# A change to a kernel

A Trainium2 kernel in Tile. Each change is traced through the code before it is run; then its result is given, and at the end why.

## The inputs

The reference program's inputs, by name, type and shape:

~~~text
x: float32 [32, 512, 64]
adj: float32 [512, 512]
L0_gnn_weight_self: float32 [64, 64]
L0_gnn_weight_neighbor: float32 [64, 64]
L0_gnn_bias: float32 [64]
L1_gnn_net_params: float32 [8192]
L2_gnn_W: float32 [64, 64]
L2_gnn_a: float32 [128]
L3_gnn_Wh: float32 [8, 64, 128]
L3_gnn_bh: float32 [8, 128]
L3_gnn_W_out: float32 [1024, 64]
L3_gnn_b_out: float32 [64]
~~~

## The kernel

This version passes the check below. Parts that the changes do not touch are left out, as marked.

~~~python
from contextlib import ExitStack
import concourse.bass as bass
import concourse.tile as tile
from concourse import mybir
from concourse.masks import make_identity
from concourse._compat import with_exitstack
F32 = mybir.dt.float32
AF = mybir.ActivationFunctionType
OP = mybir.AluOpType
AX = mybir.AxisListType
PSUM = bass.MemoryType.PSUM
P = 128
# ... lines 13 to 34 left out
):
    nc = tc.nc
    B, N, F = x.shape
    C = N // P
    H, _, D = w_heads.shape
    G = min(8, B)
    NG = B // G
    F2 = 2 * F
    const = ctx.enter_context(tc.tile_pool(name="const", bufs=1))
    xpool = ctx.enter_context(tc.tile_pool(name="xpool", bufs=1))
    tiny = ctx.enter_context(tc.tile_pool(name="tiny", bufs=4))
    ident = const.tile([P, P], F32, name="ident")
    make_identity(nc, ident)
    eps = const.tile([P, 1], F32, name="eps")
    nc.vector.memset(eps, LN_EPS)
    warm = tiny.tile([P, 1], F32, name="warm")
    nc.scalar.activation(warm, eps, AF.Sqrt)
    early = ctx.enter_context(tc.tile_pool(name="early", bufs=1))
    setup_ctx = ExitStack()
    setup = setup_ctx.enter_context(tc.tile_pool(name="setup", bufs=1))
    adj_p = setup.tile([P, C, C, P], F32, name="adj_p")
    adj_raw = setup.tile([P, C, N], F32, name="adj_raw")
    xs = [xpool.tile([P, G, C, F], F32, name=f"x{g}") for g in range(NG)]
    def load_x(g, k, step):
        nc.sync.dma_start(
            xs[g][:, k : k + step],
            x[g * G + k : g * G + k + step].rearrange("b (p c) f -> p b c f", c=C),
        )
    load_x(0, 0, 2)
    nc.sync.dma_start(adj_raw, adj.rearrange("(p c) m -> p c m", c=C))
    load_x(0, 2, 2)
    def load_blockdiag(src, name):
        t = setup.tile([P, F2], F32, name=name)
# ... lines 68 to 71 left out
    ws2 = load_blockdiag(w_self, "ws2")
    wn2 = load_blockdiag(w_nbr, "wn2")
    net = net_params.rearrange("(l f g) -> l f g", f=F, g=F)
    wl2 = [load_blockdiag(net[i], f"wl2_{i}") for i in range(net.shape[0])]
# ... lines 76 to 82 left out
    bias0_b = load_row(bias0, "bias0_b")
# ... lines 84 to 86 left out
    for k in range(2):
        rows = slice(k * F, (k + 1) * F)
        nc.gpsimd.dma_start(a12[rows, :], a_gat.rearrange("(o f) -> f o", f=F))
        nc.gpsimd.dma_start(b_out2[rows, :], b_out.rearrange("(f o) -> f o", o=1))
        nc.sync.dma_start(wh_sb[rows], w_heads.rearrange("h f d -> f h d"))
    for k in range(4, G, 2):
        load_x(0, k, 2)
    for g in range(1, NG):
        load_x(g, 0, G)
    wo_sb = const.tile([P, H, F], F32, name="wo_sb")
# ... lines 97 to 107 stand in the diff
    adj_f = adj_p.rearrange("p c k q -> p c (k q)")
    flow_neg = const.tile([P, C, N], F32, name="flow_neg")
    BC = B * C
    least = const.tile([P, BC + 1], F32, name="least")
    sound = const.tile([P, 2 + 2 * C], F32, name="sound")
    unsound = const.tile([1, 1], F32, name="unsound")
    least_out = const.tile([P, B // 2], F32, name="least_out")
    E_MAX = 5.0
    def masks():
        nc.vector.tensor_scalar(flow_neg, adj_f, 0.0, FLOW_NEG, op0=OP.is_equal, op1=OP.mult)
    root_d = const.tile([P, C], F32, name="root_d")
    urow = const.tile([P, N], F32, name="urow")
    def scales():
        own = tiny.tile([P, C], F32, name="own_edge")
# ... lines 122 to 129 left out
        root = tiny.tile([P, C], F32, name="root")
# ... lines 131 to 137 left out
        ps = acc("urow_ps", [P, N])
# ... lines 139 to 145 left out
    def judge_rows(c):
# ... lines 147 to 158 left out
    def halves(k):
        return slice(k * F, (k + 1) * F)
    def row_pair(name):
        return early.tile([P, 2, N], F32, name=name, tag="row", bufs=H + 3)
    acc_of = []
    def acc(name, shape):
        return acc_of[0].tile(shape, F32, name=name, tag=acc_of[1])
    def judge():
        own = tiny.tile([P, 1], F32, name="own")
        nc.vector.tensor_reduce(own, sound, AX.X, OP.min)
        ps = acc("own_ps", [1, P])
        nc.tensor.transpose(ps, own, ident)
        nc.vector.tensor_reduce(unsound, ps, AX.X, OP.min)
        nc.vector.tensor_scalar(unsound, unsound, 0.0, None, op0=OP.is_equal)
    def order_adj():
        for c in range(C):
            (nc.vector.tensor_copy if c % 2 == 0 else nc.scalar.copy)(
                adj_p[:, c], adj_raw[:, c].rearrange("p (q k) -> p k q", k=C)
            )
    def transpose_adj(ps):
        for k in range(C):
            pt = ps.tile([P, N], F32, name="pt", tag="ps")
            for c in range(C):
                nc.tensor.transpose(pt[:, c * P : (c + 1) * P], adj_p[:, c, k, :], ident)
            nc.scalar.copy(adj_t[:, k, :], pt)
# ... lines 184 to 197 stand in the diff
        pz = acc("size_ps", [P, 2])
        nc.tensor.matmul(pz, lhsT=wa1, rhs=size, start=True, stop=True)
        nc.vector.tensor_scalar(
            sound[:, :2], pz, 2 * E_MAX, None, op0=OP.is_le
        )
        nc.vector.tensor_scalar(wa1, wa1, wa[:, 0:1], None, op0=OP.mult)
    def flow_weights():
        whT = early.tile([P, H, 2, F], F32, name="whT", tag="row", bufs=H + 3)
# ... lines 206 to 227 left out
    def pair_transpose(ps_pool, sb_tile, h, tag, evac, ps_tag="ps"):
        pt = ps_pool.tile([P, N], F32, name=f"{tag}_ps", tag=ps_tag)
        for c in range(C):
            nc.tensor.transpose(pt[:, c * P : (c + 1) * P], h[:, c], ident)
        t = sb_tile(tag)
        evac(t, pt)
        return t
# ... lines 235 to 239 left out
    for rec in recs:
# ... lines 241 to 243 left out
    class Pair:
# ... lines 245 to 263 left out
        def scores(self, r):
            pass
        def soft(self, r, mid):
# ... lines 267 to 270 left out
            def exp(k):
                nc.scalar.activation(
                    self.p[:, k, r, :], ns[:, k], AF.Exp,
                    bias=self.negmax[:, k, r : r + 1], scale=-1.0,
# ... lines 275 to 285 left out
        def scores(self, r):
            g, x = self.terms()
            ps = ps_s.tile([P, 2, N], F32, name="s_ps")
            self.s_ps[r] = ps
            for k in range(2):
                nc.tensor.matmul(
                    ps[:, k], lhsT=g[halves(k), r * P : (r + 1) * P], rhs=x[halves(k), :],
                    start=True, stop=True,
                )
# ... lines 295 to 309 left out
        def values(self, j):
            pt = self.pts.pop(j)
            if j == 0:
                self.av = ps_v.tile([P, N], F32, name="av")
            for k in range(2):
                nc.tensor.matmul(
                    self.av[halves(k), :], lhsT=self.v(k, j), rhs=pt[k],
                    start=(j == 0), stop=(j == C - 1),
                )
        def recips(self):
            rec = recs[0]
# ... lines 321 to 346 left out
    class Heads(Pair):
        hn = {}
        hs = {}
        hx = {}
        cat = {}
        def __init__(self, b, i):
            self.b, self.i = b, i
            self.s_ps = {}
        def prep_late(self, step):
            b = self.b
            if step == -2 and self.i == 0:
                mean, rstd = (t[:, b % 2, :, None].to_broadcast([P, C, F]) for t in flow_stats[b // 2])
# ... lines 359 to 366 left out
                hs = early.tile([P, C, 2, F], F32, name="hs3", bufs=2)
                for k in range(2):
                    nc.gpsimd.tensor_tensor(
                        hs[:, :, k, :], h, root_d[:, :, None].to_broadcast([P, C, F]), OP.mult
                    )
                Heads.hs[b] = hs
                Heads.hn[b] = h
        def prep_pe(self, step):
# ... lines 375 to 389 stand in the diff
                    u.hnv = Heads.hn[b]
                    nc.tensor.matmul(
                        pss[k],
                        lhsT=m2[halves(k), 2 * u.i : 2 * u.i + 2, :].rearrange(
                            "p h f -> p (h f)"
                        ),
                        rhs=u.x[halves(k), :],
                        start=True,
                        stop=True,
# ... lines 399 to 405 stand in the diff
                for k in range(2):
                    h = 2 * i + k
                    ps = ps_m.tile([P, N], F32, name="y_ps", tag="m")
                    nc.tensor.matmul(
                        ps, lhsT=wh_sb[halves(k), h, :], rhs=self.o[halves(k), :],
                        start=True, stop=True,
                    )
                    pss.append(ps)
# ... lines 414 to 420 left out
        def terms(self):
# ... lines 422 to 427 left out
    class Out(Pair):
        def __init__(self, b):
            self.b = b
            self.s_ps = {}
# ... lines 432 to 459 left out
        def terms(self):
# ... lines 461 to 468 left out
        def end_late(self, step):
# ... lines 470 to 473 left out
            elif step == 2:
                xb = row_pair("y")[:, 0].rearrange("p (k c f) -> p k c f", k=2, c=C)
                for k in range(2):
                    nc.vector.scalar_tensor_tensor(
                        xb[:, k], self.back_ps[:, :, k], -1.0, xs[self.b // G][:, self.b % G + k],
                        op0=OP.add, op1=OP.add,
                    )
# ... lines 481 to 779 stand in the diff
                if units[u] and 0 <= k - u * C - off < span:
                    yield units[u], k - u * C - off
        exps = []
        def led_in(k):
            for u, j in at(k, -3 * C, 3 * C + END + 5):
                if u.leads(j - 3 * C):
                    yield u, j - 3 * C
        def slot(k):
# ... lines 788 to 818 left out
            if not list(led_in(k + 1)):
                while exps:
                    exps.pop(0)()
            if not now:
                mid()
            for copy in copies:
                copy()
            for u, j in at(k, END, 5):
                u.end_late(j)
            for u, j in at(k, TR, 1):
# ... lines 829 to 869 stand in the diff
    late = []
    for b in range(B):
        heads = [Heads(b, i) for i in range(H // 2)]
        for i, u in enumerate(heads):
            u.pair = heads[i // 2 * 2 : i // 2 * 2 + 2]
            flow.append(u)
            if due and due[0][0] == (b, i):
                out_unit = Out(due.pop(0)[1])
                products.append((len(flow), out_unit))
                if out_unit.b < B - 2 - 2 * LATE:
                    flow.append(out_unit)
                else:
                    late.append(out_unit)
        if b % 2 == 1:
            due.append(((b + 1, 2), b - 1))
    last = Out(B - 2)
# ... lines 886 to 892 stand in the diff
    tc: tile.TileContext,
    x: bass.AP,
    adj: bass.AP,
    w_self: bass.AP,
    w_nbr: bass.AP,
    bias0: bass.AP,
    net_params: bass.AP,
    w_gat: bass.AP,
# ... lines 901 to 906 left out
):
    nc = tc.nc
    B, N, F = x.shape
    C = N // P
    H, _, D = w_heads.shape
    G = min(8, B)
    NG = B // G
    F2 = 2 * F
    const = ctx.enter_context(tc.tile_pool(name="const", bufs=1))
    xpool = ctx.enter_context(tc.tile_pool(name="xpool", bufs=1))
    tiny = ctx.enter_context(tc.tile_pool(name="tiny", bufs=4))
    adj_p = const.tile([P, C, C, P], F32, name="adj_p")
    setup_ctx = ExitStack()
    setup = setup_ctx.enter_context(tc.tile_pool(name="setup", bufs=1))
    adj_raw = setup.tile([P, C, N], F32, name="adj_raw")
    nc.sync.dma_start(adj_raw, adj.rearrange("(p c) m -> p c m", c=C))
    xs = []
# ... lines 924 to 934 left out
    ws2 = load_blockdiag(w_self, "ws2")
    wn2 = load_blockdiag(w_nbr, "wn2")
    net = net_params.rearrange("(l f g) -> l f g", f=F, g=F)
    wl2 = [load_blockdiag(net[i], f"wl2_{i}") for i in range(net.shape[0])]
# ... lines 939 to 945 left out
    bias0_b = load_row(bias0, "bias0_b")
# ... lines 947 to 951 left out
    for k in range(2):
        rows = slice(k * F, (k + 1) * F)
# ... lines 954 to 960 left out
    ident = const.tile([P, P], F32, name="ident")
    make_identity(nc, ident)
    eps = const.tile([P, 1], F32, name="eps")
# ... lines 964 to 969 left out
    wgT2 = const.tile([P, F2], F32, name="wgT2")
    bh = const.tile([P, H], F32, name="bh")
    adj_t_ctx = ExitStack()
    adj_t_pool = adj_t_ctx.enter_context(tc.tile_pool(name="adjt", bufs=1))
    adj_t = adj_t_pool.tile([P, C, N], F32, name="adj_t")
    with tc.tile_pool(name="ps_setup", bufs=2, space=PSUM) as ps:
# ... lines 976 to 980 left out
        pw = ps.tile([P, N], F32, name="pt")
# ... lines 982 to 990 left out
        mean = tiny.tile([P, nb], F32, name="mean", bufs=NG + 1)
        nc.vector.tensor_reduce(mean, x3, AX.X, OP.add)
        nc.vector.tensor_scalar(mean, mean, 1.0 / F, None, op0=OP.mult)
        sq = pool.tile([P, nb, F], F32, name="sq")
# ... lines 995 to 998 left out
        var = tiny.tile([P, nb], F32, name="var")
        nc.vector.tensor_reduce(var, sq, AX.X, OP.add)
        std = tiny.tile([P, nb], F32, name="std")
        nc.scalar.activation(std, var, AF.Sqrt, bias=eps, scale=1.0 / F)
        rstd = tiny.tile([P, nb], F32, name="rstd", bufs=NG + 1)
# ... lines 1004 to 1006 left out
        mean, rstd = st
        h = pool.tile([P, C, 2, F], F32, name="hn")
# ... lines 1009 to 1020 left out
    def pair_transpose(ps_pool, sb_pool, h, tag, evac):
        pt = ps_pool.tile([P, N], F32, name=f"{tag}_ps", tag="ps")
        for c in range(C):
            nc.tensor.transpose(pt[:, c * P : (c + 1) * P], h[:, c], ident)
        t = sb_pool.tile([P, N], F32, name=tag)
        evac(t, pt)
        return t
    gat_stats = []
    with (
        tc.tile_pool(name="ln_a", bufs=2) as lnp,
        tc.tile_pool(name="h_a", bufs=G // 2 + 2) as hap,
        tc.tile_pool(name="work_a", bufs=3) as wk,
        tc.tile_pool(name="ps_a", bufs=4, space=PSUM) as ps_t,
        tc.tile_pool(name="ps_o", bufs=4, space=PSUM) as ps_o,
    ):
        def neighbours(lhs, tag):
            p = ps_t.tile([P, N], F32, name=f"{tag}_ps", tag="ps")
            for k in range(C):
                nc.tensor.matmul(
                    p, lhsT=lhs(k), rhs=adj_t[:, k, :], start=(k == 0), stop=(k == C - 1)
                )
            t = wk.tile([P, N], F32, name=tag)
            nc.scalar.copy(t, p)
            return t
        def project(terms, tag):
            p = ps_o.tile([P, C, 2, F], F32, name=tag, tag="po")
            for c in range(C):
                for i, (t, w) in enumerate(terms):
                    nc.tensor.matmul(
                        p[:, c],
                        lhsT=t[:, c * P : (c + 1) * P],
                        rhs=w,
                        start=(i == 0),
                        stop=(i == len(terms) - 1),
                    )
            return p
# ... lines 1057 to 1067 left out
                ht = pair_transpose(ps_t, wk, h, "ht0", nc.vector.tensor_copy)
# ... lines 1069 to 1093 left out
    wk = ctx.enter_context(tc.tile_pool(name="work_b", bufs=2))
    ps_s = ctx.enter_context(tc.tile_pool(name="ps_s", bufs=2, space=PSUM))
    ps_t = ctx.enter_context(tc.tile_pool(name="ps_t", bufs=2, space=PSUM))
    ps_v = ctx.enter_context(tc.tile_pool(name="ps_v", bufs=2, space=PSUM))
    ps_p = ctx.enter_context(tc.tile_pool(name="ps_p", bufs=2, space=PSUM))
# ... lines 1099 to 1123 left out
            rec = tiny.tile([P, C], F32, name="rec")
# ... lines 1125 to 1130 left out
        def transpose(self, j):
            if j == 0:
                self.pt = soft.tile([P, C, N], F32, name="pt_att")
            ps = ps_t.tile([P, N], F32, name="pt_ps")
            for r in range(C):
                nc.tensor.transpose(
                    ps[:, r * P : (r + 1) * P], self.p[:, r, j * P : (j + 1) * P], ident
                )
            nc.scalar.copy(self.pt[:, j, :], ps)
# ... lines 1140 to 1161 left out
        ps = ps_s.tile([P, N], F32, name="s_ps")
        nc.tensor.matmul(ps, lhsT=lhsT, rhs=rhs, start=True, stop=True)
# ... lines 1164 to 1175 left out
        def __init__(self, b):
            self.b = b
# ... lines 1178 to 1182 left out
                ht = pair_transpose(ps_p, wk, h, "ht2", nc.vector.tensor_copy)
# ... lines 1184 to 1187 left out
                pv = ps_p.tile([P, C, F2], F32, name="wh_ps", tag="ps")
# ... lines 1189 to 1195 left out
                pe = ps_p.tile([P, C, 2], F32, name="e1_ps", tag="ps")
# ... lines 1197 to 1201 left out
                e1 = tiny.tile([P, C, 2], F32, name="e1")
# ... lines 1203 to 1207 left out
            pe2 = ps_p.tile([P, N], F32, name="e2_ps", tag="ps")
            nc.tensor.matmul(pe2, lhsT=a2b[rows, :], rhs=q["wht"][rows, :], start=True, stop=True)
            self.e2 = wk.tile([P, N], F32, name="e2")
# ... lines 1211 to 1224 left out
        def end(self):
            av = self.av
            lo = wk.tile([P, C, F], F32, name="lo")
            nc.vector.tensor_scalar(lo, av, 0.0, None, op0=OP.min)
            nc.scalar.activation(lo, lo, AF.Exp)
            nc.vector.scalar_tensor_tensor(lo, lo, -1.0, av, op0=OP.add, op1=OP.max)
            xb = xs[self.b // G][:, self.b % G]
            nc.vector.tensor_tensor(xb, xb, lo, OP.add)
# ... lines 1233 to 1235 left out
        hx = {}
        def __init__(self, b, h):
            self.b, self.h = b, h
# ... lines 1239 to 1245 left out
                        ps_p, wk, hn, "hx", nc.vector.tensor_copy
# ... lines 1247 to 1268 left out
        def end(self):
            o = wk.tile([P, N], F32, name="o_att")
            nc.scalar.activation(o, self.av, AF.Identity, bias=bh[:, self.h : self.h + 1])
            cat = wk.tile([P, N], F32, name="cat", bufs=H + 5)
            nc.vector.scalar_tensor_tensor(cat, o, 0.01, o, op0=OP.mult, op1=OP.max)
            Head.cat[self.b].append(cat)
    class Out(Unit):
        def __init__(self, b):
            self.b = b
        def prep(self):
            cat = Head.cat[self.b]
            pt = ps_p.tile([F, N], F32, name="g_ps", tag="ps")
# ... lines 1281 to 1297 left out
        def end(self):
            o = wk.tile([P, C, F], F32, name="o_out")
            nc.vector.tensor_tensor(
                o, self.av, b_out_b[:, None, :].to_broadcast([P, C, F]), OP.add
            )
            nc.vector.scalar_tensor_tensor(o, o, 0.01, o, op0=OP.mult, op1=OP.max)
            xb = xs[self.b // G][:, self.b % G]
            nc.vector.tensor_tensor(xb, xb, o, OP.add)
            nc.sync.dma_start(out[self.b].rearrange("(p c) f -> p c f", c=C), xb)
    LAG = 3
    def run(units):
        units = units + [None] * 3
# ... lines 1310 to 1323 left out
    run([Gat(b) for b in range(B)])
    cap_ctx.close()
    with tc.tile_pool(name="ln_c", bufs=1) as lnp:
        flow_stats = [stats(lnp, g) for g in range(NG)]
# ... lines 1328 to 1337 left out
    with tc.tile_pool(name="flag", bufs=1) as pool:
        again = pool.tile([1, 1], mybir.dt.int32, name="again")
# ... lines 1340 to 1349 left out
def kernel(**inputs):
# ... lines 1351 to 1357 left out
    for name in _INS:
        a = _np.ascontiguousarray(inputs[name])
        arrays[f"in_{name}_dram"] = a
        args.append(
            nc.dram_tensor(
# ... lines 1363 to 1365 left out
    shape = tuple(inputs["x"].shape)
    args.append(nc.dram_tensor("out_0_dram", shape, _mybir.dt.float32, kind="ExternalOutput").ap())
# ... lines 1368 to 1371 left out
~~~

## The check

Each version is built for the chip and then run in the instruction-level simulator with its race detector on. The run must end, and the outputs must be finite and agree with the reference within bounds. A version can fail by a data race, a semaphore race, a deadlock, NaN or inf, wrong values, a read of memory that it has not written, or a refusal by the build. The simulator fills memory that was never written with NaN and refuses most reads of bytes that still belong to an earlier tile. Tile gives a tile its slot at its first write; tiles of one tag take their slots in the order in which the code first writes them, while other ready work may be reordered; a deadlock over slots is found when the kernel is built.

## Change 1, to the kernel above

~~~diff
--- before.py
+++ after.py
@@ -97,11 +97,10 @@
     nc.sync.dma_start(wo_sb, w_out.rearrange("(h d) f -> d h f", d=D))
     bh_raw = setup.tile([H, D], F32, name="bh_raw")
     nc.gpsimd.dma_start(bh_raw, b_heads)
-    wgT2 = setup.tile([P, F2], F32, name="wgT2")
+    wgv = setup.tile([P, F + 1], F32, name="wgv")
     bh = const.tile([P, H], F32, name="bh")
     m2 = const.tile([P, H, F], F32, name="m2")
     wa1 = setup.tile([P, P], F32, name="wa1")
-    wa2 = setup.tile([P, 2], F32, name="wa2")
     adj_t_ctx = ExitStack()
     adj_t_pool = adj_t_ctx.enter_context(tc.tile_pool(name="adjt", bufs=1))
     adj_t = adj_t_pool.tile([P, C, N], F32, name="adj_t")
@@ -184,14 +183,13 @@
     def gat_weights():
         pw = acc("wgT_ps", [P, F2])
         nc.tensor.transpose(pw, wg2, ident)
-        nc.scalar.copy(wgT2, pw)
+        for k in range(2):
+            nc.scalar.copy(wgv[halves(k), :F], pw[halves(k), halves(k)])
         pa = acc("wa_ps", [P, 2])
         nc.tensor.matmul(pa, lhsT=wg2, rhs=a12, start=True, stop=True)
         wa = setup.tile([P, 2], F32, name="wa")
         nc.scalar.copy(wa, pa)
-        nc.vector.memset(wa2, 0.0)
-        for k in range(2):
-            nc.vector.tensor_copy(wa2[halves(k), k : k + 1], wa[halves(k), 1:2])
+        nc.vector.tensor_copy(wgv[:, F:], wa[:, 1:2])
         nc.vector.memset(wa1, 1.0)
         size = tiny.tile([P, 2], F32, name="size")
         nc.vector.scalar_tensor_tensor(size, wa, -1.0, wa, op0=OP.mult, op1=OP.max)
@@ -375,15 +373,15 @@
             b, i = self.b, self.i
             if step == -1 and i == 0:
                 Heads.hx[b] = pair_transpose(
-                    ps_m, lambda n: wk.tile([P, N], F32, name=n), Heads.hs.pop(b), "hx",
-                    nc.scalar.copy, "m",
+                    acc_of[0], lambda n: early.tile([P, N], F32, name=n, bufs=2),
+                    Heads.hs.pop(b), "hx", nc.scalar.copy, acc_of[1],
                 )
         def leads(self, off):
             return off == END + 1 or off == -C and self.i % 2 == 0
         def row_halves(self, off):
             b, i = self.b, self.i
             if off == -C:
-                pss = [ps_m.tile([P, N], F32, name="g_ps", tag="m") for k in range(2)]
+                pss = [acc("g_ps", [P, N]) for k in range(2)]
                 for k in range(2):
                     u = self.pair[k]
                     u.x = Heads.hx[b]
@@ -399,7 +397,7 @@
                     )
                 for k in range(2):
                     u = self.pair[k]
-                    u.g = wk.tile([P, N], F32, name="g", bufs=3)
+                    u.g = early.tile([P, N], F32, name="g", bufs=3)
                     nc.scalar.copy(u.g, pss[k])
             else:
                 pss = []
@@ -481,299 +479,33 @@
                     nc.sync.dma_start(
                         out[self.b + k].rearrange("(p c) f -> p c f", c=C), xb[:, k]
                     )
-    flow_stats = [None] * (B // 2)
-    with (
-        tc.tile_pool(name="ln_a", bufs=3) as lnp,
-        tc.tile_pool(name="h_a", bufs=6) as hap,
-        tc.tile_pool(name="work_a", bufs=2) as work,
-        tc.tile_pool(name="ps_a", bufs=4, space=PSUM) as ps_t,
-        tc.tile_pool(name="ps_o", bufs=2, space=PSUM) as ps_o,
-        tc.tile_pool(name="ps_g", bufs=2, space=PSUM) as ps_g,
-    ):
-        M = B // 2
-        def pair_of(i):
-            b = 2 * i
-            return xs[b // G][:, b % G : b % G + 2]
-        def centre(to, i):
-            x4 = pair_of(i)
-            mean = tiny.tile([P, 2, C], F32, name="mean", bufs=B // 2 + 12)
-            nc.vector.tensor_reduce(mean, x4, AX.X, OP.add)
-            nc.vector.tensor_scalar(mean, mean, 1.0 / F, None, op0=OP.mult)
-            nc.vector.tensor_tensor(
-                to, x4, mean[:, :, :, None].to_broadcast([P, 2, C, F]), OP.subtract
-            )
-            return mean
-        class Norm:
-            def __init__(self, i):
-                self.i = i
-            def a(self):
-                self.h = hap.tile([P, C, 2, F], F32, name="hn")
-                self.hv = self.h.rearrange("p c k f -> p k c f")
-                centre(self.hv, self.i)
-            def square(self):
-                self.sq = lnp.tile([P, 2, C, F], F32, name="sq")
-                nc.scalar.activation(self.sq, self.hv, AF.Square)
-            def relu(self):
-                for k in range(2):
-                    nc.vector.scalar_tensor_tensor(
-                        self.hv[:, k], self.hv[:, k], 0.0,
-                        self.rstd[:, k, :, None].to_broadcast([P, C, F]),
-                        op0=OP.max, op1=OP.mult,
-                    )
-        class Spread:
-            def __init__(self):
-                self.var = tiny.tile([P, 4, 2, C], F32, name="var")
-                self.norms = []
-            def add(self, n):
-                nc.vector.tensor_reduce(self.var[:, len(self.norms)], n.sq, AX.X, OP.add)
-                self.norms.append(n)
-            def root(self):
-                self.m = len(self.norms)
-                if self.m:
-                    self.std = tiny.tile([P, 4, 2, C], F32, name="std")
-                    nc.scalar.activation(
-                        self.std[:, : self.m], self.var[:, : self.m], AF.Sqrt,
-                        bias=eps, scale=1.0 / F,
-                    )
-            def turn(self):
-                if self.m:
-                    rstd = tiny.tile([P, 4, 2, C], F32, name="rstd", bufs=B // 2 + 9)
-                    nc.vector.reciprocal(rstd[:, : self.m], self.std[:, : self.m])
-                    for j, n in enumerate(self.norms):
-                        n.rstd = rstd[:, j]
-        def neighbours(lhs):
-            p = ps_t.tile([P, N], F32, name="nt_ps", tag="ps")
-            for k in range(C):
-                nc.tensor.matmul(
-                    p, lhsT=lhs(k), rhs=adj_t[:, k, :], start=(k == 0), stop=(k == C - 1)
-                )
-            return p
-        def copied(p, tag):
-            t = work.tile([P, N], F32, name=tag)
-            nc.scalar.copy(t, p)
-            return t
-        def flipped(h, tag):
-            return pair_transpose(
-                ps_t, lambda n: work.tile([P, N], F32, name=n), h, tag, nc.scalar.copy
-            )
-        def project(terms, tag):
-            p = ps_o.tile([P, C, 2, F], F32, name=tag, tag="po")
-            for c in range(C):
-                for i, (t, w) in enumerate(terms):
-                    nc.tensor.matmul(
-                        p[:, c],
-                        lhsT=t[:, c * P : (c + 1) * P],
-                        rhs=w,
-                        start=(i == 0),
-                        stop=(i == len(terms) - 1),
-                    )
-            return p
-        class Gat:
-            def __init__(self, i, h):
-                self.i, self.h = i, h
-            def flip(self):
-                self.ht = flipped(self.h, "ht2")
-            def prepare(self):
-                self.wh_ps = project([(self.ht, wgT2)], "wh")
-                e2 = ps_t.tile([P, C, 2], F32, name="e2_ps", tag="ps")
-                for c in range(C):
-                    nc.tensor.matmul(
-                        e2[:, c], lhsT=self.ht[:, c * P : (c + 1) * P], rhs=wa2,
-                        start=True, stop=True,
-                    )
-                e1 = [ps_t.tile([P, N], F32, name="e1_ps", tag="ps") for k in range(2)]
-                for k in range(2):
-                    nc.tensor.matmul(
-                        e1[k], lhsT=wa1[halves(k), :], rhs=self.ht[halves(k), :],
-                        start=True, stop=True,
-                    )
-                self.v = work.tile([P, 2, C, F + 1], F32, name="v")
-                self.q = tiny.tile([P, C, 2], F32, name="q")
-                nc.scalar.activation(
-                    self.v[:, :, :, F].rearrange("p k c -> p c k"), e2, AF.Exp, scale=0.2
-                )
-                nc.scalar.activation(self.q, e2, AF.Exp, scale=0.8)
-                self.c = row_pair("c")
-                for k in range(2):
-                    nc.scalar.activation(self.c[:, k], e1[k], AF.Exp, scale=-0.8)
-            def weigh(self):
-                nc.vector.tensor_tensor(
-                    self.v[:, :, :, :F],
-                    self.wh_ps.rearrange("p c k f -> p k c f"),
-                    self.v[:, :, :, F : F + 1].to_broadcast([P, 2, C, F]),
-                    OP.mult,
-                )
-            def scores(self, k):
-                self.s = getattr(self, "s", []) + [[row_pair("s") for j in range(C // 2)]]
-                for j in range(C):
-                    nc.vector.scalar_tensor_tensor(
-                        self.s[k][j // 2][:, j % 2], self.c[:, k], self.q[:, j, k : k + 1],
-                        mask_t[:, j], op0=OP.max, op1=OP.mult,
-                    )
-            def values(self, k):
-                acc = ps_g.tile([P, C, F + 1], F32, name="acc")
-                self.acc = getattr(self, "acc", []) + [acc]
-                for r in range(C):
-                    for j in range(C):
-                        nc.tensor.matmul(
-                            acc[:, r],
-                            lhsT=self.s[k][j // 2][:, j % 2, r * P : (r + 1) * P],
-                            rhs=self.v[:, k, j],
-                            start=(j == 0),
-                            stop=(j == C - 1),
-                        )
-            def end(self):
-                rec = tiny.tile([P, 2, C], F32, name="rec")
-                self.sq = o = work.tile([P, 2, C, F], F32, name="o")
-                for k in range(2):
-                    nc.vector.reciprocal(rec[:, k], self.acc[k][:, :, F])
-                    nc.vector.tensor_tensor(
-                        o[:, k], self.acc[k][:, :, :F],
-                        rec[:, k, :, None].to_broadcast([P, C, F]), OP.mult,
-                    )
-                e = work.tile([P, 2, C, F], F32, name="e")
-                nc.scalar.activation(e, o, AF.Exp)
-                x4 = pair_of(self.i)
-                nc.vector.scalar_tensor_tensor(x4, o, 0.0, x4, op0=OP.max, op1=OP.add)
-                nc.vector.scalar_tensor_tensor(x4, e, 1.0, x4, op0=OP.min, op1=OP.add)
-                self.mean = centre(o, self.i)
-                nc.scalar.activation(o, o, AF.Square)
-        n0, n1, n2, gat = {}, {}, {}, {}
-        nt1b, z, po0 = {}, {}, {}
-        def make(store, i):
-            if 0 <= i < M:
-                store[i] = Norm(i)
-                return store[i]
-        acc_of[:] = ps_t, "ps"
-        def start():
-            n = make(n0, 0)
-            n.a()
-            n.square()
-            s = Spread()
-            s.add(n)
-            s.root()
-            s.turn()
-            n.relu()
-            order_adj()
-            transpose_adj(ps_t)
-        def slot(k):
-            l0, l1 = 0 <= k < M, 0 <= k - 2 < M
-            if l0:
-                x2 = pair_of(k).rearrange("p k c f -> p (k c) f")
-                nc.gpsimd.tensor_tensor(
-                    x2, x2, bias0_b[:, None, :].to_broadcast([P, 2 * C, F]), OP.add
-                )
-            if k - 3 in nt1b:
-                nt1b[k - 3] = copied(nt1b[k - 3], "nt1b")
-            if k - 1 in po0:
-                x4 = pair_of(k - 1)
-                nc.vector.tensor_tensor(
-                    x4, x4, po0.pop(k - 1).rearrange("p c k f -> p k c f"), OP.add
-                )
-            some = []
-            n = make(n1, k - 1)
-            if n:
-                n.a()
-                n.square()
-                some.append(n)
-            if l1:
-                h = n1.pop(k - 2).h
-                nt1 = copied(neighbours(lambda c: h[:, c]), "nt1")
-            if k - 4 in n2:
-                gat[k - 4] = Gat(k - 4, n2.pop(k - 4).h)
-                gat[k - 4].flip()
-            u = gat.get(k - 5)
-            if u:
-                u.scores(0)
-            if k - 3 in nt1b:
-                po = project([(nt1b.pop(k - 3), wl2[1])], "po1b")
-                x4 = pair_of(k - 3)
-                for i in range(2):
-                    nc.vector.scalar_tensor_tensor(
-                        x4[:, i], po[:, :, i, :], 0.0, x4[:, i], op0=OP.max, op1=OP.add
-                    )
-            if l0:
-                h0 = n0.pop(k).h
-                ht0 = flipped(h0, "ht0")
-            n = make(n2, k - 3)
-            if n:
-                n.a()
-                n.square()
-                some.append(n)
-            if l0:
-                nt0 = copied(neighbours(lambda c: h0[:, c]), "nt0")
-            if u:
-                u.scores(1)
-            if k - 4 in gat:
-                gat[k - 4].prepare()
-            if l1:
-                po = project([(nt1, wl2[0])], "po1a")
-                z = work.tile([P, C, F2], F32, name="z")
-                nc.scalar.activation(z, po.rearrange("p c b f -> p c (b f)"), AF.Relu)
-            n = make(n0, k + 1)
-            if n:
-                n.a()
-                n.square()
-                some.append(n)
-            if k - 6 in gat:
-                some.append(gat.pop(k - 6))
-            s = Spread()
-            for n in some:
-                s.add(n)
-            if u:
-                u.values(0)
-                u.values(1)
-            s.root()
-            if k - 4 in gat:
-                gat[k - 4].weigh()
-            s.turn()
-            for n in some:
-                if isinstance(n, Gat):
-                    flow_stats[n.i] = n.mean, n.rstd
-                else:
-                    n.relu()
-            if l0:
-                po0[k] = project([(ht0, ws2), (nt0, wn2)], "po0")
-            if l1:
-                nt1b[k - 2] = neighbours(lambda c: z[:, c, :])
-            if u:
-                u.end()
-        mask_t = setup.tile([P, C, N], F32, name="mask_t")
-        with tc.manual_schedule(
-            engines={
-                mybir.EngineType.PE,
-                mybir.EngineType.DVE,
-                mybir.EngineType.Activation,
-            }
-        ):
-            start()
-            for k in range(M + 6):
-                slot(k)
-                if k == 0:
-                    gat_weights()
-                elif k == 1:
-                    nc.vector.tensor_scalar(mask_t, adj_t, 0.0, None, op0=OP.is_gt)
-                elif k == 2:
-                    masks()
-                elif k == 3:
-                    flow_weights()
-                elif k == 4:
-                    scales()
-                elif M < k <= M + C:
-                    judge_rows(k - M - 1)
-                elif k == M + C + 1:
-                    judge()
-    adj_t_ctx.close()
-    setup_ctx.close()
-    pbuf = ctx.enter_context(tc.tile_pool(name="pbuf", bufs=2))
-    wk = ctx.enter_context(tc.tile_pool(name="work_b", bufs=2))
-    dram = ctx.enter_context(
-        tc.tile_pool(name="dram", bufs=3, space=bass.MemoryType.DRAM)
-    )
-    ps_s = ctx.enter_context(tc.tile_pool(name="ps_s", bufs=2, space=PSUM))
-    ps_m = ctx.enter_context(tc.tile_pool(name="ps_m", bufs=3, space=PSUM))
-    ps_v = ctx.enter_context(tc.tile_pool(name="ps_v", bufs=1, space=PSUM))
-    def run(units, products):
+    def any_zero():
+        def across(src, rows, name):
+            ps = ps_m.tile([P, P], F32, name=name, tag="m")
+            n = src.shape[0]
+            nc.tensor.transpose(ps[:rows, :n], src, ident[:n, :n])
+            return ps[:rows, :n]
+        own = tiny.tile([P, 1], F32, name="own")
+        nc.vector.tensor_reduce(own, least, AX.X, OP.min)
+        two = tiny.tile([1, 2], F32, name="two")
+        nc.vector.tensor_reduce(two[:, 0:1], across(own, 1, "own_ps"), AX.X, OP.min)
+        best = tiny.tile([B // 2, 2], F32, name="best")
+        nc.vector.tensor_reduce(
+            best,
+            across(least_out, B // 2, "out_ps").rearrange("b (k f) -> b k f", k=2),
+            AX.X, OP.max,
+        )
+        worst = tiny.tile([B // 2, 1], F32, name="worst")
+        nc.vector.tensor_reduce(worst, best, AX.X, OP.min)
+        nc.vector.tensor_reduce(
+            two[:, 1:2], across(worst, 1, "worst_ps"), AX.X, OP.min
+        )
+        flag = tiny.tile([1, 1], F32, name="flag")
+        nc.vector.tensor_reduce(flag, two, AX.X, OP.min)
+        nc.vector.scalar_tensor_tensor(
+            again, flag, 0.0, unsound, op0=OP.is_equal, op1=OP.max
+        )
+    def planned(units, products):
         units = units + [None] * 4
         def at(k, off, span=C):
             for u in range(len(units)):
@@ -829,41 +561,7 @@
                 u.recips()
             for u, j in at(k, -3 * C, 3 * C):
                 u.prep_late(j - 2 * C)
-        with tc.manual_schedule(
-            engines={
-                mybir.EngineType.PE,
-                mybir.EngineType.DVE,
-                mybir.EngineType.Activation,
-            }
-        ):
-            for k in range(-3 * C, len(units) * C):
-                slot(k)
-    def any_zero():
-        def across(src, rows, name):
-            ps = ps_m.tile([P, P], F32, name=name, tag="m")
-            n = src.shape[0]
-            nc.tensor.transpose(ps[:rows, :n], src, ident[:n, :n])
-            return ps[:rows, :n]
-        own = tiny.tile([P, 1], F32, name="own")
-        nc.vector.tensor_reduce(own, least, AX.X, OP.min)
-        two = tiny.tile([1, 2], F32, name="two")
-        nc.vector.tensor_reduce(two[:, 0:1], across(own, 1, "own_ps"), AX.X, OP.min)
-        best = tiny.tile([B // 2, 2], F32, name="best")
-        nc.vector.tensor_reduce(
-            best,
-            across(least_out, B // 2, "out_ps").rearrange("b (k f) -> b k f", k=2),
-            AX.X, OP.max,
-        )
-        worst = tiny.tile([B // 2, 1], F32, name="worst")
-        nc.vector.tensor_reduce(worst, best, AX.X, OP.min)
-        nc.vector.tensor_reduce(
-            two[:, 1:2], across(worst, 1, "worst_ps"), AX.X, OP.min
-        )
-        flag = tiny.tile([1, 1], F32, name="flag")
-        nc.vector.tensor_reduce(flag, two, AX.X, OP.min)
-        nc.vector.scalar_tensor_tensor(
-            again, flag, 0.0, unsound, op0=OP.is_equal, op1=OP.max
-        )
+        return slot
     flow = []
     due = []
     products = []
@@ -886,7 +584,326 @@
     flow += late
     products.append((len(flow), last))
     flow.append(last)
-    run(flow, products)
+    flow_slot = planned(flow, products)
+    flow_stats = [None] * (B // 2)
+    with (
+        tc.tile_pool(name="ln_a", bufs=3) as lnp,
+        tc.tile_pool(name="h_a", bufs=6) as hap,
+        tc.tile_pool(name="work_a", bufs=2) as work,
+        tc.tile_pool(name="ps_a", bufs=4, space=PSUM) as ps_t,
+        tc.tile_pool(name="ps_o", bufs=2, space=PSUM) as ps_o,
+        tc.tile_pool(name="ps_g", bufs=2, space=PSUM) as ps_g,
+    ):
+        M = B // 2
+        def pair_of(i):
+            b = 2 * i
+            return xs[b // G][:, b % G : b % G + 2]
+        def centre(to, i):
+            x4 = pair_of(i)
+            mean = tiny.tile([P, 2, C], F32, name="mean", bufs=B // 2 + 12)
+            nc.vector.tensor_reduce(mean, x4, AX.X, OP.add)
+            nc.vector.tensor_scalar(mean, mean, 1.0 / F, None, op0=OP.mult)
+            nc.vector.tensor_tensor(
+                to, x4, mean[:, :, :, None].to_broadcast([P, 2, C, F]), OP.subtract
+            )
+            return mean
+        class Norm:
+            def __init__(self, i):
+                self.i = i
+            def a(self):
+                self.h = hap.tile([P, C, 2, F], F32, name="hn")
+                self.hv = self.h.rearrange("p c k f -> p k c f")
+                centre(self.hv, self.i)
+            def square(self):
+                self.sq = lnp.tile([P, 2, C, F], F32, name="sq")
+                nc.scalar.activation(self.sq, self.hv, AF.Square)
+            def relu(self):
+                for k in range(2):
+                    nc.vector.scalar_tensor_tensor(
+                        self.hv[:, k], self.hv[:, k], 0.0,
+                        self.rstd[:, k, :, None].to_broadcast([P, C, F]),
+                        op0=OP.max, op1=OP.mult,
+                    )
+        class Spread:
+            def __init__(self):
+                self.var = tiny.tile([P, 4, 2, C], F32, name="var")
+                self.norms = []
+            def add(self, n):
+                nc.vector.tensor_reduce(self.var[:, len(self.norms)], n.sq, AX.X, OP.add)
+                self.norms.append(n)
+            def root(self):
+                self.m = len(self.norms)
+                if self.m:
+                    self.std = tiny.tile([P, 4, 2, C], F32, name="std")
+                    nc.scalar.activation(
+                        self.std[:, : self.m], self.var[:, : self.m], AF.Sqrt,
+                        bias=eps, scale=1.0 / F,
+                    )
+            def turn(self):
+                if self.m:
+                    rstd = tiny.tile([P, 4, 2, C], F32, name="rstd", bufs=B // 2 + 9)
+                    nc.vector.reciprocal(rstd[:, : self.m], self.std[:, : self.m])
+                    for j, n in enumerate(self.norms):
+                        n.rstd = rstd[:, j]
+        def neighbours(lhs):
+            p = ps_t.tile([P, N], F32, name="nt_ps", tag="ps")
+            for k in range(C):
+                nc.tensor.matmul(
+                    p, lhsT=lhs(k), rhs=adj_t[:, k, :], start=(k == 0), stop=(k == C - 1)
+                )
+            return p
+        def copied(p, tag):
+            t = work.tile([P, N], F32, name=tag)
+            nc.scalar.copy(t, p)
+            return t
+        def flipped(h, tag):
+            return pair_transpose(
+                ps_t, lambda n: work.tile([P, N], F32, name=n), h, tag, nc.scalar.copy
+            )
+        def project(terms, tag):
+            p = ps_o.tile([P, C, 2, F], F32, name=tag, tag="po")
+            for c in range(C):
+                for i, (t, w) in enumerate(terms):
+                    nc.tensor.matmul(
+                        p[:, c],
+                        lhsT=t[:, c * P : (c + 1) * P],
+                        rhs=w,
+                        start=(i == 0),
+                        stop=(i == len(terms) - 1),
+                    )
+            return p
+        class Gat:
+            def __init__(self, i, h):
+                self.i, self.h = i, h
+            def flip(self):
+                self.ht = flipped(self.h, "ht2")
+            def prepare(self):
+                self.wh_ps = [
+                    ps_t.tile([P, C, F + 1], F32, name="wh_ps", tag="ps") for k in range(2)
+                ]
+                for c in range(C):
+                    for k in range(2):
+                        nc.tensor.matmul(
+                            self.wh_ps[k][:, c],
+                            lhsT=self.ht[halves(k), c * P : (c + 1) * P],
+                            rhs=wgv[halves(k), :], start=True, stop=True,
+                        )
+                e1 = [ps_t.tile([P, N], F32, name="e1_ps", tag="ps") for k in range(2)]
+                for k in range(2):
+                    nc.tensor.matmul(
+                        e1[k], lhsT=wa1[halves(k), :], rhs=self.ht[halves(k), :],
+                        start=True, stop=True,
+                    )
+                self.v = work.tile([P, 2, C, F + 1], F32, name="v")
+                self.q = tiny.tile([P, C, 2], F32, name="q")
+                for k in range(2):
+                    e2 = self.wh_ps[k][:, :, F]
+                    nc.scalar.activation(self.v[:, k, :, F], e2, AF.Exp, scale=0.2)
+                    nc.scalar.activation(self.q[:, :, k], e2, AF.Exp, scale=0.8)
+                self.c = row_pair("c")
+                for k in range(2):
+                    nc.scalar.activation(self.c[:, k], e1[k], AF.Exp, scale=-0.8)
+            def weigh(self):
+                for k in range(2):
+                    nc.vector.tensor_tensor(
+                        self.v[:, k, :, :F], self.wh_ps[k][:, :, :F],
+                        self.v[:, k, :, F : F + 1].to_broadcast([P, C, F]), OP.mult,
+                    )
+            def scores(self, k):
+                self.s = getattr(self, "s", []) + [[row_pair("s") for j in range(C // 2)]]
+                for j in range(C):
+                    nc.vector.scalar_tensor_tensor(
+                        self.s[k][j // 2][:, j % 2], self.c[:, k], self.q[:, j, k : k + 1],
+                        mask_t[:, j], op0=OP.max, op1=OP.mult,
+                    )
+            def values(self):
+                self.acc = [
+                    ps_g.tile([P, C, F + 1], F32, name="acc") for k in range(2)
+                ]
+                for r in range(C):
+                    for j in range(C):
+                        for turn in range(2):
+                            for half in range(2):
+                                k = (half + turn) % 2
+                                nc.tensor.matmul(
+                                    self.acc[k][:, r],
+                                    lhsT=self.s[k][j // 2][
+                                        halves(half), j % 2, r * P : (r + 1) * P
+                                    ],
+                                    rhs=self.v[halves(half), k, j],
+                                    start=(j == 0 and turn == 0),
+                                    stop=(j == C - 1 and turn == 1),
+                                )
+            def end(self):
+                rec = tiny.tile([P, 2, C], F32, name="rec")
+                self.sq = o = work.tile([P, 2, C, F], F32, name="o")
+                for k in range(2):
+                    nc.vector.reciprocal(rec[:, k], self.acc[k][:, :, F])
+                    nc.vector.tensor_tensor(
+                        o[:, k], self.acc[k][:, :, :F],
+                        rec[:, k, :, None].to_broadcast([P, C, F]), OP.mult,
+                    )
+                e = row_pair("e")[:, 0].rearrange("p (k c f) -> p k c f", k=2, c=C)
+                nc.scalar.activation(e, o, AF.Exp)
+                x4 = pair_of(self.i)
+                nc.vector.scalar_tensor_tensor(x4, o, 0.0, x4, op0=OP.max, op1=OP.add)
+                nc.vector.scalar_tensor_tensor(x4, e, 1.0, x4, op0=OP.min, op1=OP.add)
+                self.mean = centre(o, self.i)
+                nc.scalar.activation(o, o, AF.Square)
+                ended.append(self)
+        n0, n1, n2, gat = {}, {}, {}, {}
+        ended = []
+        nt1b, z, po0 = {}, {}, {}
+        def make(store, i):
+            if 0 <= i < M:
+                store[i] = Norm(i)
+                return store[i]
+        acc_of[:] = ps_t, "ps"
+        def start():
+            n = make(n0, 0)
+            n.a()
+            n.square()
+            s = Spread()
+            s.add(n)
+            s.root()
+            s.turn()
+            n.relu()
+            order_adj()
+            transpose_adj(ps_t)
+        def slot(k, more):
+            l0, l1 = 0 <= k < M, 0 <= k - 2 < M
+            if l0:
+                x2 = pair_of(k).rearrange("p k c f -> p (k c) f")
+                nc.gpsimd.tensor_tensor(
+                    x2, x2, bias0_b[:, None, :].to_broadcast([P, 2 * C, F]), OP.add
+                )
+            if k - 3 in nt1b:
+                nt1b[k - 3] = copied(nt1b[k - 3], "nt1b")
+            if k - 1 in po0:
+                x4 = pair_of(k - 1)
+                nc.vector.tensor_tensor(
+                    x4, x4, po0.pop(k - 1).rearrange("p c k f -> p k c f"), OP.add
+                )
+            some = []
+            n = make(n1, k - 1)
+            if n:
+                n.a()
+                n.square()
+                some.append(n)
+            if l1:
+                h = n1.pop(k - 2).h
+                nt1 = copied(neighbours(lambda c: h[:, c]), "nt1")
+            if k - 4 in n2:
+                gat[k - 4] = Gat(k - 4, n2.pop(k - 4).h)
+                gat[k - 4].flip()
+            u = gat.pop(k - 5, None)
+            if u:
+                u.scores(0)
+            if k - 3 in nt1b:
+                po = project([(nt1b.pop(k - 3), wl2[1])], "po1b")
+                x4 = pair_of(k - 3)
+                for i in range(2):
+                    nc.vector.scalar_tensor_tensor(
+                        x4[:, i], po[:, :, i, :], 0.0, x4[:, i], op0=OP.max, op1=OP.add
+                    )
+            if l0:
+                h0 = n0.pop(k).h
+                ht0 = flipped(h0, "ht0")
+            n = make(n2, k - 3)
+            if n:
+                n.a()
+                n.square()
+                some.append(n)
+            if l0:
+                nt0 = copied(neighbours(lambda c: h0[:, c]), "nt0")
+            if u:
+                u.scores(1)
+            if k - 4 in gat:
+                gat[k - 4].prepare()
+            if l1:
+                po = project([(nt1, wl2[0])], "po1a")
+                z = work.tile([P, C, F2], F32, name="z")
+                nc.scalar.activation(z, po.rearrange("p c b f -> p c (b f)"), AF.Relu)
+            n = make(n0, k + 1)
+            if n:
+                n.a()
+                n.square()
+                some.append(n)
+            some += ended
+            ended.clear()
+            s = Spread()
+            for n in some:
+                s.add(n)
+            if u:
+                u.values()
+            s.root()
+            if k - 4 in gat:
+                gat[k - 4].weigh()
+            s.turn()
+            for n in some:
+                if isinstance(n, Gat):
+                    flow_stats[n.i] = n.mean, n.rstd
+                else:
+                    n.relu()
+            if l0:
+                po0[k] = project([(ht0, ws2), (nt0, wn2)], "po0")
+            if l1:
+                nt1b[k - 2] = neighbours(lambda c: z[:, c, :])
+            if more:
+                more()
+            last = gat.pop(M - 1) if k - 4 == M - 1 else None
+            if last:
+                last.scores(0)
+                last.scores(1)
+            if u:
+                u.end()
+            if last:
+                last.values()
+                last.end()
+        mask_t = setup.tile([P, C, N], F32, name="mask_t")
+        with tc.manual_schedule(
+            engines={
+                mybir.EngineType.PE,
+                mybir.EngineType.DVE,
+                mybir.EngineType.Activation,
+            }
+        ):
+            start()
+            begun = {
+                0: gat_weights,
+                1: lambda: nc.vector.tensor_scalar(mask_t, adj_t, 0.0, None, op0=OP.is_gt),
+                2: masks,
+                3: flow_weights,
+                4: scales,
+                M + 4: judge,
+            }
+            for c in range(C):
+                begun[M + c] = lambda c=c: judge_rows(c)
+            for k in range(M + 5):
+                slot(k, begun.get(k))
+                if k == M + 1:
+                    for i in range(-3 * C, -1):
+                        flow_slot(i)
+    adj_t_ctx.close()
+    setup_ctx.close()
+    pbuf = ctx.enter_context(tc.tile_pool(name="pbuf", bufs=2))
+    wk = ctx.enter_context(tc.tile_pool(name="work_b", bufs=2))
+    dram = ctx.enter_context(
+        tc.tile_pool(name="dram", bufs=3, space=bass.MemoryType.DRAM)
+    )
+    ps_s = ctx.enter_context(tc.tile_pool(name="ps_s", bufs=2, space=PSUM))
+    ps_m = ctx.enter_context(tc.tile_pool(name="ps_m", bufs=3, space=PSUM))
+    ps_v = ctx.enter_context(tc.tile_pool(name="ps_v", bufs=1, space=PSUM))
+    acc_of[:] = ps_m, "m"
+    with tc.manual_schedule(
+        engines={
+            mybir.EngineType.PE,
+            mybir.EngineType.DVE,
+            mybir.EngineType.Activation,
+        }
+    ):
+        for k in range(-1, (len(flow) + 4) * C):
+            flow_slot(k)
 @with_exitstack
 def general_form(
     ctx: ExitStack,
~~~

### Trace

1. The hunks, in order.
- Setup: `wgT2` and `wa2` are replaced by `wgv` [P, F+1].
- `gat_weights`: two ScalarE copies of the diagonal blocks of `pw` into `wgv[:, :F]`, one VectorE copy into `wgv[:, F:]`.
- `Heads.prep_pe` and `row_halves`: `hx_ps` and `g_ps` come from `acc_of`; `hx` (bufs 2) and `g` (bufs 3) move from `wk` to `early`.
- The first phase moves below the flow plan; `run` becomes `planned`, returning `slot`.
- `Gat.prepare`: two `wh_ps` tiles [P, C, F+1] in `ps_t`, tag "ps", with K=F matmuls. `e2` is column F of them.
- `Gat.values`: K=F half matmuls into two `acc` tiles of `ps_g`.
- `Gat.end`: `e` moves to tag "row"; an `ended` list.
- `slot`: `more()` runs inside; the last Gat finishes early; the loop runs to M+5; `flow_slot(-3C..-2)` is traced after slot M+1.
- `acc_of[:] = ps_m, "m"` for the second phase.

2. Shapes. `halves(k)` splits P, so F=64, F2=128. `pt` [P, N] is one matmul output in `neighbours`, so N ≤ 512; take N=512, C=4. This agrees with the passing schedule: `M + C + 1` = M+5 is the last k of `range(M + 6)`. `wh_ps[k]` holds 4×65×4 = 1040 bytes, inside one 2 KiB bank.

3. `wgv`. Rows `halves(k)` columns 0..63 come from `pw[halves(k), halves(k)]`; column 64 comes from `wa[:, 1:2]`. All 128×65 elements are written in slot 0; the first read is `prepare` in slot 4. Source and destination start on the same partition, 0 or 64. The old `wa2` put `wa[halves(k),1]` in column k with zeros elsewhere, so `ht[halves(k)]ᵀ · wa[halves(k),1]` equals the old `e2[:, c, k]`. The values match.

4. Row tiles in `prepare`. k=0 uses partitions 0..63 and writes `wh_ps[0]`; k=1 uses 64..127 and writes `wh_ps[1]`. Each row tile has its own PSUM tile and bank. Every matmul has start=True and nothing accumulates, so cleared bits harm nothing.

5. Slots of tag "ps", bufs 4. Can the held `wh_ps` tiles exhaust them? At `prepare` in slot k: `wh_ps`×2 and `e1`×2 are four tiles. Earlier "ps" tiles are `nt1b[k-3]` (copied at the top of the slot), `nt1`, `ht2_ps`, `ht0_ps`, `nt0`, each evacuated by an `nc.scalar.copy` traced before `prepare`. `e1` is released by the Exp in `prepare`, `wh_ps` by `weigh` in the same slot. The next "ps" write is `nt1b[k - 2] = neighbours(...)` after `weigh`, then `more()`. One tile (`nt1b`) is held across the slot boundary, leaving three for `more()`; after slot M+1, l1 holds (k-2 = M-1 < M), so `nt1b[M-1]` is held while `flow_slot` asks for `hx_ps` and two `g_ps`. Three remain and each is copied out at once. No cycle appears among the printed lines.

6. `values`, run by hand for r=0, j=0:
- turn 0, half 0: k=0, rows 0..63 into `acc[0][:, 0]`, start=True.
- turn 0, half 1: k=1, rows 64..127 into `acc[1][:, 0]`, start=True.
- turn 1, half 0: k=1, rows 0..63 into `acc[1][:, 0]`, start=False.
- turn 1, half 1: k=0, rows 64..127 into `acc[0][:, 0]`, start=False.
Then j=1, turn 0: half 0 into `acc[0]`, half 1 into `acc[1]`.

7. The arithmetic. Each `acc[k][:, r]` gets both halves for all four j: eight matmuls, the first with start, the last (j=3, turn 1) with stop. The start for r=1 clears the bank's bits only after the group for r=0 is complete. The two groups live in different banks. In serial execution the sum is right.

8. Who writes each bank? The second and third matmul are back to back: row tile 64..127 writes `acc[1][:, 0]`, then row tile 0..63 accumulates onto the same bytes of the same bank. The fourth and fifth repeat this on `acc[0]`: rows 64..127, then rows 0..63. Output partitions are all 128 in each case, so the quadrants coincide, with 65 fp32 columns per matmul.

9. Does anything separate them? The Trainium skill, "PSUM — Partial Sum Buffer", states that different row tiles may not access one bank at the same time, that software must synchronise them, and that two such TensorE writes of one tiling mode into one bank quadrant raise the collision error at four or more fp32 columns. The Trainium skill, "TensorE: Matmul & The Clock Gate", says matmuls start and end in program order, but matmuls in distinct row groups run concurrently, starting about 4 ns apart. Program order therefore leaves the two writes overlapping. Tile gives two TensorE instructions queue order only, which does not cover different row tiles in one bank. The loop has no wait and no other instruction between them. The old `values(k)` used K=128 throughout, one row tile. This is a bank conflict, first met at k=5, where `u = gat.pop(0)` calls `u.values()`, and on every later Gat.

10. The Gat schedule. Gat i is made in slot i+4, scored and ended in slot i+5, and its statistics are taken from `ended` in slot i+6. In slot M+3 Gat M-1 is made, prepared, weighed and popped as `last`; `u` is Gat M-2. Both end there, and slot M+4 adds both to `Spread`. `o` has bufs 2 in `work`: `o` of M-3 is read in slot M+3 before the two new writes, so two suffice. `acc` has bufs 2: `u.end()` releases both before `last.values()`. `var` has four rows; at most three norms plus one Gat, or two Gats.

11. Tag "row", bufs H+3. In slot M+3 `u` holds nothing of `s` after `u.values()`; `last.c` plus four `s` tiles, then `e` make six at most. `H // 2` heads grouped by `heads[i // 2 * 2 : ...]` and the due key `(b + 1, 2)` give H ≥ 6, so nine slots or more. Enough.

12. Early flow slots. After slot M+1, `flow_stats[i]` is set for i ≤ M-5. Unit 0 (b=0) needs `flow_stats[0]`, set in slot 6, which needs M ≥ 5. `root_d` comes from `scales` in slot 4, `m2` from `flow_weights` in slot 3. Whether slots -12..-2 name `wk`, `ps_s` or `ps_m` before they exist rests on lines 788 to 818, which are left out.

13. SBUF. `early` gains `hx` 2×2 KiB and `g` 3×2 KiB during the first phase; `work` loses `e` at 2×2 KiB. The total cannot be formed from the printed lines.

14. Weighing. The slot counts and values close. The finding of step 9 is two TensorE writes from different row tiles into one PSUM bank with only queue order between them, present on every schedule since TensorE is manually ordered. A refusal for space or an unseen name would come earlier but is only possible. The forecast is a failure by PSUM bank conflict in `Gat.values`.

Verdict before the run: it fails with a data race (chance of passing: 27 in 100).

### Result

The version failed with a data race.

~~~text
PsumBankConflict: PSUM bank conflict (core 0): PE WRITE(acc_765) and the earlier PE WRITE(acc_765) both use PSUM bank 7, partitions 0-31, and nothing orders them: the earlier instruction is PE instruction #214 and engine PE is only synchronized with PE instructions through #198. PSUM collision: two Tensor Engine matmuls from different row tiles (stationary operands at SBUF partitions 64 and 0, tiling mode 64x128) write the same PSUM bank quadrant (partitions 0-127 and 0-127) without ordering. The PE array runs different row tiles of one tiling mode concurrently; on trn2 this is NRT error 1004 (PSUM_COLLISION) at 4 or more fp32 columns per matmul and silently wrong sums at 1-2 columns.
Prior Instruction I-767 :  PE Matmult wait:S[DVE_49]>=133 out=[dt.float32@acc_765_set:[[260, 128], [1, 65]]] in=[dt.float32@v_572_set+33540:[[520, 64], [1, 65]], dt.float32@s_717_set+65536:[[1024, 64], [1, 128]]] start_tensor_calc=True stop_tensor_calc=False tile_size=(64, 128) tile_position=(64, 0) 
Current Instruction I-768 :  PE Matmult out=[dt.float32@acc_765_set:[[260, 128], [1, 65]]] in=[dt.float32@v_572_set+260:[[520, 64], [1, 65]], dt.float32@s_717_set:[[1024, 64], [1, 128]]] start_tensor_calc=False stop_tensor_calc=False tile_size=(64, 128) tile_position=(0, 0) 
~~~

## Trying a fix

Step 9 found this fault. I-767 (tile_position 64, `self.acc[1]` at turn 0) and I-768 (position 0, turn 1) both write `acc_765` in bank 7 unordered. With all eight banks allotted, one full-height matmul per `k`, `r`, `j` must replace the half pairs.

~~~diff
--- before.py
+++ after.py
@@ -723,16 +723,12 @@
                 for r in range(C):
                     for j in range(C):
-                        for turn in range(2):
-                            for half in range(2):
-                                k = (half + turn) % 2
-                                nc.tensor.matmul(
-                                    self.acc[k][:, r],
-                                    lhsT=self.s[k][j // 2][
-                                        halves(half), j % 2, r * P : (r + 1) * P
-                                    ],
-                                    rhs=self.v[halves(half), k, j],
-                                    start=(j == 0 and turn == 0),
-                                    stop=(j == C - 1 and turn == 1),
-                                )
+                        for k in range(2):
+                            nc.tensor.matmul(
+                                self.acc[k][:, r],
+                                lhsT=self.s[k][j // 2][:, j % 2, r * P : (r + 1) * P],
+                                rhs=self.v[:, k, j],
+                                start=(j == 0),
+                                stop=(j == C - 1),
+                            )
             def end(self):
                 rec = tiny.tile([P, 2, C], F32, name="rec")
~~~

Each `acc` bank now receives four matmuls per `r`, all over 128 rows, so no second row tile writes it and queue order suffices. `prepare` keeps its half matmuls, one bank per half. No tile or slot is added. The remaining risk is a fault that the early stop hid, in the moved flow slots or the closing Gat, where several lines are left out. The printed counts close, so a pass is likely. Chance of passing: 77 in 100.

The patched version passed the check.

The pass confirms that the half matmuls of `values` were the fault, and that no later one fails this check; the patched version was not run on a chip. It cures the fault and gives up only the row split in `values`. "must replace" is too strong: any form with one row tile per bank, or a wait between two, would do. No other printed place needs mending: `prepare` keeps each half in its own bank.

## Why change 1 failed

The rule stands in the Trainium skill, "PSUM — Partial Sum Buffer": different row tiles of one tiling mode must not write one bank quadrant unsynchronised, and on trn2 this raises error 1004 at four or more fp32 columns, so a chip would be harmed too. Before the change, `values(k)` contracted over all 128 partitions, a single row tile, for which queue order is enough.

The trace in hindsight. Steps 6, 8 and 9 decided it, and they hold. N=512 was taken, not derived; the stride 260 = C×65 confirms C=4.

Two slips change nothing: step 1's M+5 is the exclusive bound of `range(M + 5)`, so the last slot is M+4, and the tile that step 2 calls `pt` in `neighbours` is `p`.

Steps 12 and 13 rested on left-out lines. The patched version built and passed, so the early slots named no pool before it existed, SBUF fitted, and the slot counts of steps 5, 10 and 11 held no deadlock.

To carry over. When a K=128 matmul is split into partition halves, list consecutive matmuls with their stationary start partition and output tile. Check that no bank quadrant is written from two row tiles of one tiling mode with only TensorE queue order between them.
